# Ternary-weight feed-forward followed by windowed grouped-query attention for one layer

A Trainium2 kernel in raw Bass, and a series of changes to it. Each change is traced through the code, then its result is given.

The feed-forward part normalises 16 token tiles in four blocks, turns three weight matrices into ternary values, and then runs each tile through gate/up matmuls, an 8-bit rounding step, a down matmul and a sigmoid gate. All five engines run their own instruction streams, and counting semaphores order every hand-over between them. Per-tile buffers such as `inter`, `q8`, `q8_t` and `tile_gate` have two slots chosen by `ring`, and the gate and the up chunks each alternate between two PSUM banks, with two `relu` slots. The scalar, vector and tensor engines run ahead by one or two tiles, with a prologue, a `Fori` loop over tile pairs and a tail. The attention part then projects, rotates and scores blocks of 512 tokens in a loop over batch and key/value head.

## The inputs

The reference program's inputs, by name, type and shape:

~~~text
L0_attn_x: float32 [2, 1024, 512]
L0_attn_wq: float32 [512, 4096]
L0_attn_wk: float32 [512, 1024]
L0_attn_wv: float32 [512, 1024]
L0_attn_wo: float32 [4096, 512]
L0_ffn_w_gate: float32 [1376, 512]
L0_ffn_w_up: float32 [1376, 512]
L0_ffn_w_down: float32 [512, 1376]
L0_ffn_s_gate: float32 [1]
L0_ffn_s_up: float32 [1]
L0_ffn_s_down: float32 [1]
~~~

## The kernel

This version passes the check below. Parts that the changes do not touch are left out, as marked.

~~~python
import math
import concourse.bass as bass
from concourse import mybir
from concourse.alu_op_type import AluOpType as ALU
F32 = mybir.dt.float32
F32R = mybir.dt.float32r
BF16 = mybir.dt.bfloat16
U32 = mybir.dt.uint32
ACT = mybir.ActivationFunctionType
AX = mybir.AxisListType
P = 128
BATCH, SEQ, HID = 2, 1024, 512
HEADS, KV_HEADS, HD = 32, 8, 128
GROUP = HEADS // KV_HEADS
INTER = 1376
KT = HID // P
TILES = BATCH * SEQ // P
TPB = SEQ // P
BLK = 512
TPK = BLK // P
IT = (INTER + P - 1) // P
IPAD = IT * P
IREST = INTER - (IT - 1) * P
CHUNKS = [(0, 512), (512, 512), (1024, IPAD - 1024)]
NC = len(CHUNKS)
EPS = 1e-5
SQRT7 = math.sqrt(7.0)
MAGIC = 1.5 * 2.0**23
SM_SCALE = HD**-0.5
NEG = -3.0e38
ITERS = BATCH * KV_HEADS
PIECES = GROUP + GROUP + 2
def wait(eng, sem, value):
    if isinstance(value, int) and value <= 0:
        return
    eng.wait_ge(sem, value)
class Arena:
    def __init__(self, nc):
        self.nc, self.at = nc, (nc.sbuf_base + 63) // 64 * 64
    def tensor(self, name, shape, dtype):
        size = 2 if dtype == BF16 else 4
        for n in shape[1:]:
            size *= n
        t = self.nc.alloc_sbuf_tensor_at(name, shape, dtype, offset=self.at)
        self.at += (size + 63) // 64 * 64
        assert self.at <= self.nc.sbuf_usable_end, (name, self.at)
        return t
def build_kernel(nc, x, wq, wk, wv, wo, w_gate, w_up, w_down, scale_gate, scale_up, scale_down, rope, masks, out):
    arena = Arena(nc)
    banks = [nc.alloc_psum_tensor(f"bank{i}", [P, 512], F32) for i in range(8)]
# ... lines 51 to 54 left out
    g_dram = nc.dram_tensor("ffn_gate_scratch", [BATCH * SEQ, HID], F32, kind="Internal").ap()
# ... lines 56 to 60 left out
def norm_and_ffn(nc, arena, banks, x, w_gate, w_up, w_down, scale_gate, scale_up, scale_down, masks,
# ... lines 62 to 65 left out
    w_t = [arena.tensor(f"w_t{m}", [P, KT, IPAD], BF16) for m in range(2)]
    wd_t = arena.tensor("wd_t", [P, IT, HID], BF16)
    w_int = [arena.tensor(f"w_int{m}", [P, IT * HID], BF16) for m in range(2)]
    vq = arena.tensor("vq", [P, 2, HID], F32)
    qz = arena.tensor("qz", [P, 2, HID], BF16)
    unused = arena.tensor("unused", [P, 2, HID], BF16)
    stats = arena.tensor("stats", [P, TPK, 6], F32)
    mv = arena.tensor("mv", [P, TPK, 2], F32)
    rs = arena.tensor("rs", [P, 4, TPK], F32)
    abs_sum = arena.tensor("abs_sum", [P, TILES], F32)
    beta = arena.tensor("beta", [P, TILES], F32)
    xk = arena.tensor("xk", [P, TILES], F32)
    w_abs = arena.tensor("w_abs", [P, 3], F32)
    w_mean = arena.tensor("w_mean", [P, 3], F32)
    w_inv = arena.tensor("w_inv", [P, 3], F32)
    w_scale = arena.tensor("w_scale", [P, 3], F32)
    s_in = arena.tensor("s_in", [P, 3], F32)
    c_gate = arena.tensor("c_gate", [P, TILES], F32)
    tile_gate = arena.tensor("tile_gate", [P, 2], F32)
    c_up = arena.tensor("c_up", [P, TILES], F32)
    ones = arena.tensor("ones", [P, P], F32)
    gamma = arena.tensor("gamma", [P, 2], F32)
# ... lines 88 to 90 left out
    shared = arena.at
    xb = arena.tensor("xb", [P, 2, TPK, HID], F32)
    w_raw = [arena.tensor(f"w_raw{m}", [P, IT * HID], F32) for m in range(2)]
    arena.at = shared
    relu = arena.tensor("relu", [P, 2, 512], F32)
    inter = arena.tensor("inter", [P, 2, IPAD], F32)
    q8 = arena.tensor("q8", [P, 2, IPAD], BF16)
    q8_t = arena.tensor("q8_t", [P, 2, IT, P], BF16)
    ex = arena.tensor("ex", [P, HID], F32)
    gout = arena.tensor("gout", [P, 2, HID], F32)
    s_const, s_scale, s_pad, s_ones, s_ident = sem("s_const"), sem("s_scale"), sem("s_pad"), sem("s_ones"), sem("s_ident")
    s_x = [sem(f"s_x{i}") for i in range(2)]
    s_w = [sem(f"s_w{i}") for i in range(3)]
# ... lines 104 to 106 left out
    s_wabs, s_wsum, s_winv, s_wscaled, s_wint, s_wtr, s_wt = (
        sem(n) for n in ("s_wabs", "s_wsum", "s_winv", "s_wscaled", "s_wint", "s_wtr", "s_wt"))
    s_cgu, s_gu, s_relu, s_ug, s_inter, s_v8, s_q8, s_q8tr, s_q8t, s_down, s_exp, s_cd, s_g, s_gout = (
        sem(n) for n in ("s_cgu", "s_gu", "s_relu", "s_ug", "s_inter", "s_v8", "s_q8", "s_q8tr", "s_q8t", "s_down",
                         "s_exp", "s_cd", "s_g", "s_gout"))
    s_gout = [s_gout, sem("s_gout1")]
    s_den, s_tile_gate = sem("s_den"), sem("s_tile_gate")
    x_blocks = x.rearrange("b (k t p) n -> p (b k) t n", p=P, t=TPK)
    NB = TILES // TPK
    W_TR = [(m, i) for m in range(3) for i in range(0, IT, 2)]
    with nc.Block() as block:
        @block.sync
        def _(sp):
# ... lines 120 to 124 left out
            def load(m, w):
                raw = w_raw[m % 2][:, :].rearrange("p (t n) -> p t n", n=HID)
                sp.dma_start(raw[:, 0:IT - 1, :], w[0:(IT - 1) * P, :].rearrange("(t p) n -> p t n", p=P)).then_inc(s_w[m], 16)
                sp.dma_start(raw[0:IREST, IT - 1, :], w[(IT - 1) * P:INTER, :]).then_inc(s_w[m], 16)
            load(0, w_gate)
            load(1, w_up)
            for b in range(2, NB):
# ... lines 132 to 134 left out
                sp.dma_start(xb[:, b % 2, :, :], x_blocks[:, b, :, :]).then_inc(s_x[b % 2], 16)
            sp.wait_ge(s_pad, 3)
            sp.dma_start(w_raw[0][:, 0:KT * IPAD].rearrange("p (t n) -> p t n", n=IPAD)[:, :, 0:INTER],
                         w_down.rearrange("(t p) n -> p t n", p=P)).then_inc(s_w[2], 16)
            def store(t, ring):
                sp.wait_ge(s_g, t + 1)
                sp.dma_start(g_dram[bass.ds(t * P, P), :], gout[:, ring, :]).then_inc(s_gout[ring], 16)
            with sp.Fori(0, TILES // 2) as i:
                for ring in range(2):
                    store(2 * i + ring, ring)
            for ring in range(2):
                sp.wait_ge(s_gout[ring], 16 * (TILES // 2))
        @block.gpsimd
        def _(pool):
            pool.memset(ones[:, :], 1.0).then_inc(s_ones, 1)
            for m in range(3):
                if m == 2:
                    pool.wait_ge(s_wint, 1)
                    pool.memset(w_raw[0][:, 0:KT * IPAD].rearrange("p (t n) -> p t n", n=IPAD)[:, :, INTER:IPAD],
                                0.0).then_inc(s_pad, 1)
                pool.wait_ge(s_winv, m + 1)
                pool.wait_ge(s_w[m], 32 if m < 2 else 16)
                pool.wait_ge(s_pad, 3 if m == 2 else 2)
                raw = w_raw[m % 2]
                pool.tensor_scalar(raw[:, :], raw[:, :], w_inv[:, m:m + 1], MAGIC, ALU.mult, ALU.add).then_inc(s_wscaled, 1)
            def combine(t, ring):
                for c, (at, n) in enumerate(CHUNKS):
                    pool.wait_ge(s_ug, NC * t + c + 1)
                    part = inter[:, ring, at:at + n]
                    pool.tensor_tensor(part, part, relu[:, (NC * ring + c) % 2, 0:n], ALU.mult).then_inc(s_inter, 1)
            with pool.Fori(0, TILES // 2) as i:
                for ring in range(2):
                    combine(2 * i + ring, ring)
        @block.scalar
        def _(act):
            def norm_block(b):
                act.wait_ge(s_var, b + 1)
                act.activation(rs[:, 1, :], rs[:, 0, :], ACT.Sqrt).then_inc(s_root, 1)
                for j in range(TPK):
                    t = TPK * b + j
                    act.wait_ge(s_xn, t + 1)
                    wait(act, s_abs, t - 1)
                    act.activation(unused[:, t % 2, :], xb[:, b % 2, j, :], ACT.Abs,
                                   accum_out=abs_sum[:, t:t + 1]).then_inc(s_abs, 1)
                for j in range(TPK):
                    t = TPK * b + j
                    act.wait_ge(s_vq, t + 1)
                    wait(act, s_qt, t - 1)
                    act.wait_ge(s_abs, t + 1)
                    act.activation(qz[:, j % 2, :], vq[:, j % 2, :], ACT.Copy, bias=-MAGIC).then_inc(s_qz, 1)
                    act.wait_ge(s_xt, t + 1)
                    tok = (t % TPB) * P
                    act.activation(xn_hi[:, t // TPB, :, tok:tok + P],
                                   banks[t % 2][:, :].rearrange("p (k n) -> p k n", k=KT), ACT.Copy).then_inc(s_hi, 1)
            def abs_weights(m):
                act.wait_ge(s_w[m], 32 if m < 2 else 16)
                act.wait_ge(s_pad, 3 if m == 2 else 2)
                if m == 2:
                    act.wait_ge(s_wtr, IT // 2 + 1)
                act.activation(w_int[m % 2][:, :], w_raw[m % 2][:, :], ACT.Abs,
                               accum_out=w_abs[:, m:m + 1]).then_inc(s_wabs, 1)
            def round_weights(m):
                act.wait_ge(s_wscaled, m + 1)
                act.wait_ge(s_wabs, m + 1)
                act.activation(w_int[m % 2][:, :], w_raw[m % 2][:, :], ACT.Copy, bias=-MAGIC).then_inc(s_wint, 1)
            norm_block(0)
            abs_weights(0)
            norm_block(1)
            abs_weights(1)
            round_weights(0)
            norm_block(2)
            round_weights(1)
            norm_block(3)
            abs_weights(2)
            round_weights(2)
            def gate_up(t, ring):
                act.wait_ge(s_cgu, 1)
                act.activation(tile_gate[:, ring:ring + 1], c_gate[:, t:t + 1] if isinstance(t, int) else
                               c_gate[:, bass.ds(t, 1)], ACT.Copy).then_inc(s_tile_gate, 1)
                act.wait_ge(s_tile_gate, t + 1)
                for c, (at, n) in enumerate(CHUNKS):
                    k = NC * t + c
                    act.wait_ge(s_gu, k + 1)
                    wait(act, s_inter, k - 1)
                    act.activation(relu[:, (NC * ring + c) % 2, 0:n], banks[(NC * ring + c) % 2][:, 0:n], ACT.Relu,
                                   scale=tile_gate[:, ring:ring + 1]).then_inc(s_relu, 1)
            def quantise(t, ring):
                act.wait_ge(s_v8, t + 1)
                wait(act, s_q8tr, 2 * t - 2)
                act.activation(q8[:, ring, :], inter[:, ring, :], ACT.Copy, bias=-MAGIC).then_inc(s_q8, 1)
                for half in range(2):
                    n = 8 if half == 0 else IT - 8
                    act.wait_ge(s_q8tr, 2 * t + half + 1)
                    wait(act, s_down, t - 1)
                    src = banks[4 + half][:, :].bitcast(BF16)
                    act.activation(q8_t[:, ring, 8 * half:8 * half + n, :],
                                   src[:, 0:n * P].rearrange("p (i n) -> p i n", n=P), ACT.Copy).then_inc(s_q8t, 1)
            def sigmoid(t, ring):
                act.wait_ge(s_down, t + 1)
                act.wait_ge(s_cd, t + 1)
                wait(act, s_g, t)
                act.activation(ex[:, :], banks[6 + ring][:, :], ACT.Exp, scale=n_down[:, ring:ring + 1]).then_inc(s_exp, 1)
            gate_up(0, 0)
            gate_up(1, 1)
            quantise(0, 0)
            def tile_step(t, ring):
                gate_up(t + 2, ring)
                quantise(t + 1, 1 - ring)
                sigmoid(t, ring)
            tile_step(0, 0)
            tile_step(1, 1)
            with act.Fori(1, TILES // 2 - 1) as i:
                for ring in range(2):
                    tile_step(2 * i + ring, ring)
            quantise(TILES - 1, 1)
            sigmoid(TILES - 2, 0)
            sigmoid(TILES - 1, 1)
        @block.vector
        def _(dve):
            steps = [0]
            def link(ins):
                steps[0] += 1
                ins.then_inc(s_step, 1)
                dve.wait_ge(s_step, steps[0])
            for m in range(2):
                dve.memset(w_raw[m][IREST:P, (IT - 1) * HID:IT * HID], 0.0).then_inc(s_pad, 1)
            dve.wait_ge(s_const, 16)
            dve.tensor_copy(ident_bf[:, :], ident).then_inc(s_ident, 1)
            def norm_block(b):
                dve.wait_ge(s_x[b % 2], 16 * (b // 2 + 1))
                for j in range(TPK):
                    last = dve.bn_stats(stats[:, j, :], xb[:, b % 2, j, :])
                link(last)
                for j in range(TPK):
                    last = dve.bn_aggr(mv[:, j, :], stats[:, j, :])
                link(last)
                dve.tensor_scalar(rs[:, 0, :], mv[:, :, 1], EPS, None, ALU.add).then_inc(s_var, 1)
                dve.wait_ge(s_root, b + 1)
                link(dve.reciprocal(rs[:, 2, :], rs[:, 1, :]))
                link(dve.tensor_tensor(rs[:, 3, :], rs[:, 2, :], rs[:, 2, :], ALU.mult))
                link(dve.tensor_tensor(rs[:, 3, :], rs[:, 3, :], rs[:, 0, :], ALU.mult))
                link(dve.tensor_scalar(rs[:, 3, :], rs[:, 3, :], -0.5, 1.5, ALU.mult, ALU.add))
                link(dve.tensor_tensor(rs[:, 2, :], rs[:, 2, :], rs[:, 3, :], ALU.mult))
                for j in range(TPK):
                    xj = xb[:, b % 2, j, :]
                    dve.tensor_scalar(xj, xj, mv[:, j, 0:1], rs[:, 2, j:j + 1], ALU.subtract, ALU.mult).then_inc(s_xn, 1)
                dve.wait_ge(s_abs, TPK * (b + 1))
                cols = slice(TPK * b, TPK * (b + 1))
                link(dve.tensor_scalar(beta[:, cols], abs_sum[:, cols], 1.0 / HID, None, ALU.mult))
                link(dve.tensor_scalar(xk[:, cols], beta[:, cols], EPS, None, ALU.add))
                link(dve.reciprocal(xk[:, cols], xk[:, cols]))
                link(dve.tensor_scalar(xk[:, cols], xk[:, cols], SQRT7, None, ALU.mult))
                dve.wait_ge(s_xn, TPK * (b + 1))
                def scale_tile(j):
                    t = TPK * b + j
                    wait(dve, s_qz, t - 1)
                    dve.tensor_scalar(vq[:, j % 2, :], xb[:, b % 2, j, :], xk[:, t:t + 1], MAGIC,
                                      ALU.mult, ALU.add).then_inc(s_vq, 1)
                def split_tile(j):
                    t = TPK * b + j
                    tok = (t % TPB) * P
                    dve.wait_ge(s_hi, t + 1)
                    at = (slice(None), t // TPB, slice(None), slice(tok, tok + P))
                    dve.tensor_tensor(xn_lo[at], banks[t % 2][:, :].rearrange("p (k n) -> p k n", k=KT),
                                      xn_hi[at].bitcast(F32), ALU.subtract).then_inc(s_lo, 1)
                    dve.wait_ge(s_qt, t + 1)
                    dve.tensor_scalar(xq_t[:, :, t * P:(t + 1) * P],
                                      banks[2 + t % 2][:, 0:256].bitcast(BF16).rearrange("p (k n) -> p k n", k=KT),
                                      7.0, -8.0, ALU.min, ALU.max).then_inc(s_xq, 1)
                scale_tile(0)
                scale_tile(1)
                for j in range(TPK):
                    split_tile(j)
                    if j + 2 < TPK:
                        scale_tile(j + 2)
            def weight_scale(m):
                dve.wait_ge(s_wsum, m + 1)
                link(dve.tensor_scalar(w_mean[:, m:m + 1], banks[7][:, m:m + 1], 1.0 / (INTER * HID), None, ALU.mult))
                link(dve.tensor_scalar(w_inv[:, m:m + 1], w_mean[:, m:m + 1], EPS, None, ALU.add))
                dve.reciprocal(w_inv[:, m:m + 1], w_inv[:, m:m + 1]).then_inc(s_winv, 1)
                link(dve.tensor_tensor(w_scale[:, m:m + 1], w_mean[:, m:m + 1], s_in[:, m:m + 1], ALU.mult))
            def ternary(k):
                m, i = W_TR[k]
                n = min(2, IT - i)
                dve.wait_ge(s_wtr, k + 1)
                src = banks[4 + k % 2][:, :].bitcast(BF16)[:, 0:n * 4 * P]
                if m < 2:
                    dst = w_t[m][:, :, i * P:(i + n) * P].rearrange("p k (i n) -> p i k n", n=P)
                    src = src.rearrange("p (i k n) -> p i k n", i=n, k=KT)
                else:
                    dst, src = wd_t[:, i:i + n, :], src.rearrange("p (i n) -> p i n", n=HID)
                dve.tensor_scalar(dst, src, 1.0, -1.0, ALU.min, ALU.max).then_inc(s_wt, 1)
            norm_block(0)
# ... lines 328 to 332 left out
            norm_block(3)
            for k in range(2 * (IT // 2 + 1)):
                ternary(k)
            weight_scale(2)
            dve.tensor_scalar(c_up[:, :], beta[:, :], w_scale[:, 1:2], None, ALU.mult)
            dve.tensor_scalar(c_gate[:, :], beta[:, :], w_scale[:, 0:1], None, ALU.mult).then_inc(s_cgu, 1)
            dve.wait_ge(s_cgu, 1)
            for k in range(2 * (IT // 2 + 1), len(W_TR)):
                ternary(k)
            def up_gate(t, ring):
                for c, (at, n) in enumerate(CHUNKS):
                    k = NC * t + c
                    dve.wait_ge(s_relu, k + 1)
                    wait(dve, s_q8, t - 1)
                    dve.scalar_tensor_tensor(inter[:, ring, at:at + n], banks[2 + (NC * ring + c) % 2][:, 0:n],
                                             c_up[:, t:t + 1] if isinstance(t, int) else c_up[:, bass.ds(t, 1)],
                                             relu[:, (NC * ring + c) % 2, 0:n], ALU.mult, ALU.mult).then_inc(s_ug, 1)
            base = [steps[0]]
            SMALL = 5
            def scales(t, ring):
                count = [0]
                def link_tile(ins):
                    count[0] += 1
                    ins.then_inc(s_step, 1)
                    dve.wait_ge(s_step, base[0] + SMALL * t + count[0])
# ... lines 358 to 370 left out
            def silu(t, ring):
# ... lines 372 to 375 left out
                dve.wait_ge(s_den, 2 * t + 2)
                if isinstance(t, int):
                    wait(dve, s_gout[ring], 16 * (t // 2))
                else:
                    dve.wait_ge(s_gout[ring], 16 * (t // 2))
                dve.scalar_tensor_tensor(gout[:, ring, :], banks[6 + ring][:, :], c_down[:, ring:ring + 1], ex[:, :],
# ... lines 382 to 385 left out
            scales(1, 1)
            def tile_step(t, ring):
                silu_first = t
                up_gate(t + 2, ring)
                silu(silu_first, ring)
                scales(t + 2, ring)
            tile_step(0, 0)
            tile_step(1, 1)
            with dve.Fori(1, TILES // 2 - 1) as i:
                for ring in range(2):
                    tile_step(2 * i + ring, ring)
            silu(TILES - 2, 0)
            silu(TILES - 1, 1)
        @block.tensor
        def _(pe):
# ... lines 401 to 403 left out
            def norm_block(b):
                for j in range(TPK):
                    t = TPK * b + j
                    pe.wait_ge(s_xn, t + 1)
                    wait(pe, s_lo, t - 1)
                    for k in range(KT):
                        last = pe.transpose(banks[t % 2][:, k * P:(k + 1) * P], xb[:, b % 2, j, k * P:(k + 1) * P], ident)
                    last.then_inc(s_xt, 1)
                    pe.wait_ge(s_qz, t + 1)
                    wait(pe, s_xq, t - 1)
                    for k in range(KT):
                        last = pe.transpose(banks[2 + t % 2][:, 0:256].bitcast(BF16)[:, k * P:(k + 1) * P],
                                            qz[:, j % 2, k * P:(k + 1) * P], ident_bf[:, :])
                    last.then_inc(s_qt, 1)
            def sum_weights(m):
                pe.wait_ge(s_wabs, m + 1)
                pe.matmul(banks[7][:, m:m + 1], ones[:, :], w_abs[:, m:m + 1], start=True, stop=True).then_inc(s_wsum, 1)
            def transpose_weights(k):
# ... lines 422 to 424 left out
                dst = banks[4 + k % 2][:, :].bitcast(BF16)
                for n in range(min(2, IT - i)):
                    for q in range(4):
                        if m < 2:
                            src = w_int[m][:, (i + n) * HID + q * P:(i + n) * HID + (q + 1) * P]
                        else:
                            src = w_int[0][:, q * IPAD + (i + n) * P:q * IPAD + (i + n + 1) * P]
                        last = pe.transpose(dst[:, (4 * n + q) * P:(4 * n + q + 1) * P], src, ident_bf[:, :])
                last.then_inc(s_wtr, 1)
            norm_block(0)
            sum_weights(0)
            norm_block(1)
            sum_weights(1)
            norm_block(2)
            norm_block(3)
            for k in range(2 * (IT // 2 + 1)):
                transpose_weights(k)
            sum_weights(2)
            for k in range(2 * (IT // 2 + 1), len(W_TR)):
                transpose_weights(k)
            pe.wait_ge(s_xq, TILES)
            pe.wait_ge(s_lo, TILES)
            pe.wait_ge(s_wt, len(W_TR))
            def gate_up(t, ring):
                for c, (at, n) in enumerate(CHUNKS):
                    k = NC * t + c
                    slot = (NC * ring + c) % 2
                    wait(pe, s_relu, k - 1)
                    wait(pe, s_ug, k - 1)
                    for m in range(2):
                        for q in range(KT):
                            lhs = xq_t[:, q, t * P:(t + 1) * P] if isinstance(t, int) else xq_t[:, q, bass.ds(t * P, P)]
                            last = pe.matmul(banks[2 * m + slot][:, 0:n], lhs, w_t[m][:, q, at:at + n],
                                             start=(q == 0), stop=(q == KT - 1))
                    last.then_inc(s_gu, 1)
            def transpose_q8(t, ring):
                pe.wait_ge(s_q8, t + 1)
                wait(pe, s_q8t, 2 * t)
                for half in range(2):
                    for i in range(8 * half, min(IT, 8 * half + 8)):
                        dst = banks[4 + half][:, :].bitcast(BF16)
                        last = pe.transpose(dst[:, (i % 8) * P:(i % 8 + 1) * P], q8[:, ring, i * P:(i + 1) * P], ident_bf[:, :])
                    last.then_inc(s_q8tr, 1)
            def down(t, ring):
                pe.wait_ge(s_q8t, 2 * t + 2)
                wait(pe, s_g, t - 1)
                for i in range(IT):
                    last = pe.matmul(banks[6 + ring][:, :], q8_t[:, ring, i, :], wd_t[:, i, :],
                                     start=(i == 0), stop=(i == IT - 1))
                last.then_inc(s_down, 1)
            gate_up(0, 0)
            gate_up(1, 1)
            transpose_q8(0, 0)
            down(0, 0)
            def tile_step(t, ring):
                gate_up(t + 2, ring)
                transpose_q8(t + 1, 1 - ring)
                down(t + 1, 1 - ring)
            tile_step(0, 0)
            tile_step(1, 1)
            with pe.Fori(1, TILES // 2 - 1) as i:
                for ring in range(2):
                    tile_step(2 * i + ring, ring)
            transpose_q8(TILES - 1, 1)
            down(TILES - 1, 1)
def attention(nc, arena, banks, x, wq, wk, wv, wo, rope, xn_hi, xn_lo, const, g_dram, out):
    sem = nc.alloc_semaphore
    ident, on_or_before, after, after_t = (const[:, i, :] for i in range(4))
    QK = GROUP + 1
    w_hi = arena.tensor("w_hi", [P, GROUP + 2, KT, HD], F32R)
    w_lo = arena.tensor("w_lo", [P, GROUP + 2, KT, HD], F32R)
    wo_hi = arena.tensor("wo_hi", [P, GROUP, HID], F32R)
    wo_lo = arena.tensor("wo_lo", [P, GROUP, HID], F32R)
    raw = arena.tensor("raw", [P, 2, HID], F32)
    acc = arena.tensor("acc", [P, TPB, HID], F32)
    q_hi = arena.tensor("q_hi", [P, 2, GROUP, BLK], F32R)
    q_lo = arena.tensor("q_lo", [P, 2, GROUP, BLK], F32R)
    k_hi = arena.tensor("k_hi", [P, SEQ], F32R)
    k_lo = arena.tensor("k_lo", [P, SEQ], F32R)
    v_t = arena.tensor("v_t", [P, BLK], F32)
    v = arena.tensor("v", [P, TPB, HD], F32)
    prob = arena.tensor("prob", [P, 2, GROUP, P], F32)
    pt = arena.tensor("pt", [P, 2, GROUP, P], F32)
    o_hi = arena.tensor("o_hi", [P, GROUP, P], F32R)
    o_lo = arena.tensor("o_lo", [P, GROUP, P], F32R)
    rot_a = arena.tensor("rot_a", [P, 2, BLK], F32)
    rot_b = arena.tensor("rot_b", [P, 2, BLK], F32)
    cos_sin = arena.tensor("cos_sin", [P, 2, SEQ], F32)
    neg = arena.tensor("neg", [P, P], F32)
    negmax = arena.tensor("negmax", [P, 2, GROUP], F32)
    rowsum = arena.tensor("rowsum", [P, 2, GROUP], F32)
    rinv = arena.tensor("rinv", [P, 2, GROUP], F32)
    end = arena.at
    arena.at = (nc.sbuf_base + 63) // 64 * 64
    x_out = arena.tensor("x_out", [P, TPB, HID], F32)
    arena.at = (nc.sbuf_base + 63) // 64 * 64 + BATCH * KT * SEQ * 4
    g_out = arena.tensor("g_out", [P, TPB, HID], F32)
    arena.at = end
    bank_s = [banks[0], banks[1]]
    bank_pt, bank_pv, bank_wo, bank_vt = banks[2], banks[3], banks[4], banks[5]
    bank_chunk = [banks[6], banks[7]]
    s_rope, s_neg = sem("s_rope"), sem("s_neg")
    s_wload = [sem("s_wload0"), sem("s_wload1")]
    s_whi, s_wlo = sem("s_whi"), sem("s_wlo")
    s_chunk, s_swap, s_rot_a, s_rot_b, s_rot, s_qkhi, s_qklo = (
        sem(n) for n in ("s_chunk", "s_swap", "s_rot_a", "s_rot_b", "s_rot", "s_qkhi", "s_qklo"))
    s_vcopy, s_vt, s_v = sem("s_vcopy"), sem("s_vt"), sem("s_v")
    s_scores, s_cur, s_merged, s_negmax, s_shift, s_pexp, s_sum, s_rinv, s_prob = (
# ... lines 533 to 536 left out
    def heads(t):
        return t.rearrange("p (h n) -> p h n", h=GROUP)
    def over_heads(m):
        return m.unsqueeze(1).to_broadcast([P, GROUP, P])
    def over_keys(v4):
        return v4.unsqueeze(2).to_broadcast([P, GROUP, P])
    NCH = GROUP + 2
    V = GROUP + 1
    def halves(s):
        order = [(c, h) for c in range(NCH) for h in range(2)]
        flat = [(2, *order[0])] + [(2, *o) for o in order[1:4]] + [(1, *o) for o in order[4:]]
        slots = {2: [None, None, flat[0]], 3: flat[1:4], 0: flat[4:7], 1: flat[7:10]}
        slots[2][0:2] = flat[10:12]
        return slots[s]
    def finished(s, place):
        ahead, c, h = halves(s)[place]
        return (ahead, c) if h == 1 else None
    SPLIT_AT = {0: [0], 1: [1], 2: [2], 3: [3], 4: [4], 5: [5]}
    def loops(eng, body):
        body(0, False)
        with eng.Fori(1, ITERS - 1) as it:
            body(it, False)
        body(ITERS - 1, True)
    def wq_piece(kv, c):
        w, head = ((wk, kv), *[(wq, kv * GROUP + i) for i in range(GROUP)], (wv, kv))[c]
        return w.rearrange("(k p) n -> p k n", p=P)[:, :, bass.ds(head * HD, HD)]
    with nc.Block() as block:
        @block.sync
        def _(sp):
            sp.dma_start(cos_sin[:, :, :], rope).then_inc(s_rope, 16)
            def load(count, ring, src, dst):
                wait(sp, s_wlo, count - 1)
                sp.dma_start(dst, src).then_inc(s_wload[ring], 16)
            for c in range(NCH):
                load(c, c % 2, wq_piece(0, c), raw[:, c % 2, :].rearrange("p (k n) -> p k n", k=KT))
            def body(it, last):
                kv = it % KV_HEADS
                for h in range(GROUP):
                    load(NCH + PIECES * it + h, h % 2, wo[bass.ds((kv * GROUP + h) * HD, HD), :], raw[:, h % 2, :])
                if not last:
                    kv_next = (it + 1) % KV_HEADS
                    for c in range(NCH):
                        load(NCH + PIECES * it + GROUP + c, c % 2, wq_piece(kv_next, c),
                             raw[:, c % 2, :].rearrange("p (k n) -> p k n", k=KT))
            def load_tail(b):
                sp.wait_ge(s_chunk, NCH * 2 * KV_HEADS)
                wait(sp, s_out, 16 * b)
                rows = lambda a: a.rearrange("(b t p) n -> b p t n", b=BATCH, p=P)
                sp.dma_start(x_out[:, :, :], x[b, :, :].rearrange("(t p) n -> p t n", p=P)).then_inc(s_tail, 16)
                sp.dma_start(g_out[:, :, :], rows(g_dram)[b, :, :, :]).then_inc(s_tail, 16)
            def store_tail(b):
                sp.wait_ge(s_final, TPB * (b + 1))
                sp.dma_start(out[b, :, :].rearrange("(t p) n -> p t n", p=P), g_out[:, :, :]).then_inc(s_out, 16)
            body(0, False)
            with sp.Fori(1, KV_HEADS) as it:
                body(it, False)
            load_tail(0)
            body(KV_HEADS, False)
            store_tail(0)
            with sp.Fori(KV_HEADS + 1, ITERS - 1) as it:
                body(it, False)
            body(ITERS - 1, True)
# ... lines 599 to 602 left out
        def _(pe):
            pe.wait_ge(s_rope, 16)
            def project(it, block, par, c, half):
                bank = bank_chunk[c % 2]
                n = NCH * block + c
                if half == 0:
                    if c in (0, 1):
                        before = c + GROUP
                        if before == V:
                            wait(pe, s_vcopy, block)
                        else:
                            wait(pe, s_swap, 2 * QK * block)
                            wait(pe, s_rot_a, QK * block)
                    else:
                        wait(pe, s_swap, 2 * (QK * block + c - 1))
                        wait(pe, s_rot_a, QK * block + c - 1)
# ... lines 619 to 621 left out
                for k in range(2 * half, 2 * half + 2):
                    for i, (w, xn) in enumerate(((w_hi, xn_hi), (w_hi, xn_lo), (w_lo, xn_hi))):
                        rhs = xn[:, batch, k, cols] if isinstance(batch, int) else \
                            xn[:, bass.ds(batch, 1), k, cols].rearrange("p a n -> p (a n)")
                        last = pe.matmul(bank[:, :], w[:, c, k, :], rhs,
                                         start=(k == 0 and i == 0), stop=(k == KT - 1 and i == 2))
                if half == 1:
                    last.then_inc(s_chunk, 1)
            def transpose_v(block):
                wait(pe, s_vcopy, block + 1)
                wait(pe, s_v, block)
                for i in range(TPK):
                    last = pe.transpose(bank_vt[:, i * P:(i + 1) * P], v_t[:, i * P:(i + 1) * P], ident)
                last.then_inc(s_vt, 1)
            def scores(tile, block, j):
# ... lines 637 to 639 left out
                first = j == 0
                keys = slice(j * P, (j + 1) * P) if first else slice((j - 1) * P, (j + 1) * P)
                n = P if first else 2 * P
                par, t = j // TPK % 2, j % TPK
                for h in range(GROUP):
# ... lines 645 to 649 left out
            def body(it, last_it):
                for j in range(TPB):
                    tile, s = TPB * it + j, j % TPK
                    block = 2 * it + j // TPK
                    def piece(place):
                        ahead, c, half = halves(s)[place]
                        b = block + ahead
                        nxt = j // TPK + ahead
                        if nxt >= 2 and last_it:
                            return
                        project(it if nxt < 2 else it + 1, b, nxt % 2, c, half)
                    pe.wait_ge(s_prob, tile + 1)
                    wait(pe, s_ptc, tile)
# ... lines 663 to 704 left out
        def _(act):
            def swap(block, par, c):
                r, slot = QK * block + c, (par + c) % 2
                act.wait_ge(s_chunk, NCH * block + c + 1)
                wait(act, s_rot, r - 1)
                half = HD // 2
                act.activation(rot_b[0:half, slot, :], bank_chunk[c % 2][half:P, :], ACT.Copy).then_inc(s_swap, 1)
                act.activation(rot_b[half:P, slot, :], bank_chunk[c % 2][0:half, :], ACT.Copy).then_inc(s_swap, 1)
            def high(block, par, c):
                r, slot = QK * block + c, (par + c) % 2
                act.wait_ge(s_rot, r + 1)
                if c == 0:
                    wait(act, s_scores, TPK * block - 3)
                    dst = k_hi[:, par * BLK:(par + 1) * BLK]
                else:
                    wait(act, s_scores, TPK * (block - 1))
                    dst = q_hi[:, par, c - 1, :]
                act.activation(dst, rot_a[:, slot, :], ACT.Copy).then_inc(s_qkhi, 1)
            def copy_v(block):
                act.wait_ge(s_chunk, NCH * (block + 1))
                wait(act, s_vt, block)
                act.activation(v_t[:, :], bank_chunk[V % 2][:, :], ACT.Copy).then_inc(s_vcopy, 1)
            def place_v(block, par):
                wait(act, s_vt, block + 1)
                wait(act, s_pv, TPK * block - 3)
                act.activation(v[:, par * TPK:(par + 1) * TPK, :],
                               bank_vt[:, :].rearrange("p (t n) -> p t n", n=HD), ACT.Copy).then_inc(s_v, 1)
            def split(count, ring, uses, dst):
                if isinstance(count, int):
                    act.wait_ge(s_wload[ring], 16 * (count // 2 + 1))
                else:
                    act.wait_ge(s_wload[ring], (count // 2 + 1) * 16)
                wait(act, *uses)
                act.activation(dst, raw[:, ring, :], ACT.Copy).then_inc(s_whi, 1)
            def copy_current(tile, j):
                act.wait_ge(s_scores, tile + 1)
                wait(act, s_ptr, tile - 1)
                for b in range(2):
                    src = bank_s[b][:, :].rearrange("p (h s n) -> p h s n", h=2, s=2)[:, :, 1, :]
                    act.activation(prob[:, j % 2, 2 * b:2 * b + 2, :], src, ACT.Copy).then_inc(s_cur, 1)
            def exponential(tile, j):
                act.wait_ge(s_shift, tile + 1)
                act.activation(prob[:, j % 2, :, :], prob[:, j % 2, :, :], ACT.Exp, scale=SM_SCALE).then_inc(s_pexp, 1)
            def flat(w, c):
                return w[:, c, :, :].rearrange("p k n -> p (k n)")
            def body(it, last_it):
                for j in range(TPB):
                    tile, s = TPB * it + j, j % TPK
                    block = 2 * it + j // TPK
                    def chunk(place, step):
# ... lines 755 to 760 left out
                        if c == V:
                            if step == 0:
                                copy_v(block + ahead)
                        else:
                            (swap, high)[step](block + ahead, nxt % 2, c)
                    if j == 0:
# ... lines 767 to 803 left out
        def _(dve):
            dve.memset(neg[:, :], NEG).then_inc(s_neg, 1)
            def rotate_a(block, par, c):
                r, slot = QK * block + c, (par + c) % 2
                dve.wait_ge(s_swap, 2 * (r + 1))
                wait(dve, s_qklo, r - 1)
                dve.tensor_tensor(rot_a[:, slot, :], bank_chunk[c % 2][:, :], cos_sin[:, 0, par * BLK:(par + 1) * BLK],
                                  ALU.mult).then_inc(s_rot_a, 1)
            def rotate(block, par, c):
                r, slot = QK * block + c, (par + c) % 2
                dve.wait_ge(s_rot_b, r + 1)
                dve.wait_ge(s_rot_a, r + 1)
                dve.tensor_tensor(rot_a[:, slot, :], rot_a[:, slot, :], rot_b[:, slot, :], ALU.add).then_inc(s_rot, 1)
            def merge(tile, j):
                cur = prob[:, j % 2, :, :]
                copied = 2 * (tile + 1) if isinstance(tile, int) else dve.to_reg(2 * (tile + 1))
                dve.wait_ge(s_neg, 1)
                dve.wait_ge(s_cur, copied)
                for b in range(2):
                    mask = after_t.bitcast(U32).unsqueeze(1).to_broadcast([P, 2, P])
                    if j % TPB == 0:
                        src = neg[:, :].unsqueeze(1).to_broadcast([P, 2, P])
                    else:
                        src = bank_s[b][:, :].rearrange("p (h s n) -> p h s n", h=2, s=2)[:, :, 0, :]
                    last = dve.copy_predicated(prob[:, j % 2, 2 * b:2 * b + 2, :], mask, src)
# ... lines 829 to 832 left out
            def sums(tile, j):
                dve.wait_ge(s_pexp, tile + 1)
                dve.tensor_reduce(rowsum[:, j % 2, :], prob[:, j % 2, :, :], AX.X, ALU.add).then_inc(s_sum, 1)
                dve.wait_ge(s_sum, tile + 1)
                wait(dve, s_prob, tile - 1)
                dve.reciprocal(rinv[:, j % 2, :], rowsum[:, j % 2, :]).then_inc(s_rinv, 1)
# ... lines 839 to 842 left out
                    def chunk(place, step):
                        if finished(s, place) is None:
                            return
                        ahead, c = finished(s, place)
                        nxt = j // TPK + ahead
                        if c == V or (nxt >= 2 and last_it):
                            return
                        (rotate_a, rotate)[step](block + ahead, nxt % 2, c)
# ... lines 851 to 886 left out
        def _(pool):
            def rotate_b(block, par, c):
                r, slot = QK * block + c, (par + c) % 2
                pool.wait_ge(s_swap, 2 * (r + 1))
                pool.tensor_tensor(rot_b[:, slot, :], rot_b[:, slot, :], cos_sin[:, 1, par * BLK:(par + 1) * BLK],
                                   ALU.mult).then_inc(s_rot_b, 1)
            def low(block, par, c):
                r, slot = QK * block + c, (par + c) % 2
                pool.wait_ge(s_qkhi, r + 1)
                if c == 0:
                    hi, lo = (t[:, par * BLK:(par + 1) * BLK] for t in (k_hi, k_lo))
                else:
                    hi, lo = (t[:, par, c - 1, :] for t in (q_hi, q_lo))
                pool.tensor_tensor(lo, rot_a[:, slot, :], hi.bitcast(F32), ALU.subtract).then_inc(s_qklo, 1)
            def split(count, ring, hi, lo):
                pool.wait_ge(s_whi, count + 1)
                pool.tensor_tensor(lo, raw[:, ring, :], hi.bitcast(F32), ALU.subtract).then_inc(s_wlo, 1)
            def shift(tile, j):
                pool.wait_ge(s_negmax, tile + 1)
                cur = prob[:, j % 2, :, :]
                pool.tensor_tensor(cur, cur, over_keys(negmax[:, j % 2, :]), ALU.add).then_inc(s_shift, 1)
            def normalise(tile, j):
                pool.wait_ge(s_rinv, tile + 1)
                cur = prob[:, j % 2, :, :]
                pool.tensor_tensor(cur, cur, over_keys(rinv[:, j % 2, :]), ALU.mult).then_inc(s_prob, 1)
            def flat(w, c):
                return w[:, c, :, :].rearrange("p k n -> p (k n)")
# ... lines 914 to 917 left out
                    def chunk(place, step):
                        if finished(s, place) is None:
                            return
                        ahead, c = finished(s, place)
                        nxt = j // TPK + ahead
                        if c == V or (nxt >= 2 and last_it):
                            return
                        (rotate_b, low)[step](block + ahead, nxt % 2, c)
# ... lines 926 to 941 left out
            def clear(j):
                pool.memset(acc[:, j, :], 0.0).then_inc(s_clear, 1)
# ... lines 944 to 977 left out
_INS = ['L0_attn_x', 'L0_attn_wq', 'L0_attn_wk', 'L0_attn_wv', 'L0_attn_wo', 'L0_ffn_w_gate', 'L0_ffn_w_up',
        'L0_ffn_w_down', 'L0_ffn_s_gate', 'L0_ffn_s_up', 'L0_ffn_s_down']
def kernel(**inputs):
# ... lines 981 to 993 left out
    for name, a in [(n, inputs[n]) for n in _INS] + [("rope", rope), ("masks", masks)]:
        a = _np.ascontiguousarray(a)
        arrays[f"in_{name}_dram"] = a
        args.append(nc.dram_tensor(f"in_{name}_dram", a.shape, _mybir.dt.from_np(a.dtype), kind="ExternalInput").ap())
    shape = (BATCH, SEQ, HID)
    args.append(nc.dram_tensor("out_0_dram", shape, _mybir.dt.float32, kind="ExternalOutput").ap())
# ... lines 1000 to 1003 left out
~~~

## The check

Each version is built for the chip and then run in the instruction-level simulator with its race detector on. The run must end, and the outputs must be finite and agree with the reference within bounds. A version can fail by a data race (a PSUM bank conflict among them), a semaphore race, a deadlock, NaN or inf, wrong values, a read of memory that it has not written, or a refusal by the build. The simulator fills memory that was never written with NaN and refuses most reads of bytes that still belong to an earlier tile.

## Change 1, to the kernel above

~~~diff
--- before.py
+++ after.py
@@ -237,15 +237,12 @@
             gate_up(0, 0)
             gate_up(1, 1)
             quantise(0, 0)
-            def tile_step(t, ring):
-                gate_up(t + 2, ring)
-                quantise(t + 1, 1 - ring)
-                sigmoid(t, ring)
-            tile_step(0, 0)
-            tile_step(1, 1)
-            with act.Fori(1, TILES // 2 - 1) as i:
+            with act.Fori(0, TILES // 2 - 1) as i:
                 for ring in range(2):
-                    tile_step(2 * i + ring, ring)
+                    t = 2 * i + ring
+                    gate_up(t + 2, ring)
+                    quantise(t + 1, 1 - ring)
+                    sigmoid(t, ring)
             quantise(TILES - 1, 1)
             sigmoid(TILES - 2, 0)
             sigmoid(TILES - 1, 1)
@@ -476,15 +473,12 @@
             gate_up(1, 1)
             transpose_q8(0, 0)
             down(0, 0)
-            def tile_step(t, ring):
-                gate_up(t + 2, ring)
-                transpose_q8(t + 1, 1 - ring)
-                down(t + 1, 1 - ring)
-            tile_step(0, 0)
-            tile_step(1, 1)
-            with pe.Fori(1, TILES // 2 - 1) as i:
+            with pe.Fori(0, TILES // 2 - 1) as i:
                 for ring in range(2):
-                    tile_step(2 * i + ring, ring)
+                    t = 2 * i + ring
+                    gate_up(t + 2, ring)
+                    transpose_q8(t + 1, 1 - ring)
+                    down(t + 1, 1 - ring)
             transpose_q8(TILES - 1, 1)
             down(TILES - 1, 1)
 def attention(nc, arena, banks, x, wq, wk, wv, wo, rope, xn_hi, xn_lo, const, g_dram, out):
~~~

The change removes the peeled `tile_step(0, 0)` and `tile_step(1, 1)` on the scalar and tensor engines and starts both `Fori` loops at 0. Two things are to be checked: whether the register-valued waits on `s_q8tr`, `s_down` and `s_g` hold correct, non-negative thresholds when `i` is 0, and whether the loops with their prologue and tail cover each tile once, with the right ring.

With `i` in a register, `wait` no longer returns early for `value <= 0` but issues `eng.wait_ge`. At `i` = 0, `ring` = 0, `quantise(t + 1, 1 - ring)` waits for `s_q8tr` at 2·1 − 2 = 0 and `s_down` at 0, `sigmoid(t, ring)` waits for `s_g` at 0, and `down(t + 1, 1 - ring)` waits for `s_g` at 0. A counter at 0 meets each of these. At `ring` = 1 the same four are 2, 1, 1 and 1. The others are positive: `gate_up(2)` starts at k = 6, so its `k - 1` waits are 5 to 7. No threshold is negative, and each equals the integer that the peeled call used.

`Fori(0, TILES // 2 - 1)` makes 7 trips, t = 0 to 13. The scalar engine does `gate_up` 0, 1 and 2–15, `quantise` 0, 1–14 and 15, `sigmoid` 0–13, 14 and 15. The tensor engine does `gate_up` 0–15 and `transpose_q8` and `down` 0, 1–14 and 15. Tile t + 2 has parity `ring` and tile t + 1 has parity `1 - ring`, so every slot and bank index matches its tile.

Verdict: it passes the check.

Result: the version passed the check.

## Change 2, to the kernel above

~~~diff
--- before.py
+++ after.py
@@ -217,7 +217,7 @@
                     act.wait_ge(s_gu, k + 1)
                     wait(act, s_inter, k - 1)
                     act.activation(relu[:, (NC * ring + c) % 2, 0:n], banks[(NC * ring + c) % 2][:, 0:n], ACT.Relu,
-                                   scale=tile_gate[:, ring:ring + 1]).then_inc(s_relu, 1)
+                                   scale=c_gate[:, t:t + 1] if isinstance(t, int) else c_gate[:, bass.ds(t, 1)]).then_inc(s_relu, 1)
             def quantise(t, ring):
                 act.wait_ge(s_v8, t + 1)
                 wait(act, s_q8tr, 2 * t - 2)
@@ -237,15 +237,12 @@
             gate_up(0, 0)
             gate_up(1, 1)
             quantise(0, 0)
-            def tile_step(t, ring):
-                gate_up(t + 2, ring)
-                quantise(t + 1, 1 - ring)
-                sigmoid(t, ring)
-            tile_step(0, 0)
-            tile_step(1, 1)
-            with act.Fori(1, TILES // 2 - 1) as i:
+            with act.Fori(0, TILES // 2 - 1) as i:
                 for ring in range(2):
-                    tile_step(2 * i + ring, ring)
+                    t = 2 * i + ring
+                    gate_up(t + 2, ring)
+                    quantise(t + 1, 1 - ring)
+                    sigmoid(t, ring)
             quantise(TILES - 1, 1)
             sigmoid(TILES - 2, 0)
             sigmoid(TILES - 1, 1)
~~~

The change makes the `Relu` activation take its scale straight from `c_gate` instead of `tile_gate`, and starts the scalar engine's `Fori` at 0 without peeled tiles. Two things are to be checked: whether `activation` reads column `t` of `c_gate` when the scale's offset is held in a register, and whether the waits in `quantise` and `sigmoid` have valid thresholds when `i` is 0.

In the loop, `gate_up` receives t + 2 as a register expression and the scale becomes `c_gate[:, bass.ds(t, 1)]`, one fp32 column of the `[P, TILES]` tensor. The `Copy` into `tile_gate` already addresses its input by that expression, and `up_gate` on the vector engine passes `c_up[:, bass.ds(t, 1)]` as a per-partition scalar. The Trainium skill's ScalarE page gives scale as an immediate or a `[128,1]` pointer operand, so the register only supplies that pointer's offset. Indices run 0–15 over 16 columns. The vector engine writes all of `c_gate` once, with `.then_inc(s_cgu, 1)`, and `act.wait_ge(s_cgu, 1)` opens each `gate_up`. No printed line rewrites it, so the scale is the value that was copied before.

At `i` = 0, `ring` = 0, `quantise(1, 1)` waits for `s_q8tr` at 0 and `s_down` at 0, then `s_q8tr` at 3 and 4; `sigmoid(0, 0)` waits for `s_g` at 0. At `ring` = 1 the first two and `s_g` are 2, 1 and 1. Zero is met at once and nothing is negative. Seven trips give t = 0–13, and the tail quantises 15 and finishes 14 and 15.

Verdict: it passes the check.

Result: the version passed the check.

## Change 3, on top of change 2

~~~diff
--- before.py
+++ after.py
@@ -217,7 +217,7 @@
                     act.wait_ge(s_gu, k + 1)
                     wait(act, s_inter, k - 1)
                     act.activation(relu[:, (NC * ring + c) % 2, 0:n], banks[(NC * ring + c) % 2][:, 0:n], ACT.Relu,
-                                   scale=c_gate[:, t:t + 1] if isinstance(t, int) else c_gate[:, bass.ds(t, 1)]).then_inc(s_relu, 1)
+                                   scale=tile_gate[:, ring:ring + 1]).then_inc(s_relu, 1)
             def quantise(t, ring):
                 act.wait_ge(s_v8, t + 1)
                 wait(act, s_q8tr, 2 * t - 2)
~~~

The change makes the `Relu` activation in `gate_up` take its scale from `tile_gate[:, ring:ring + 1]` again instead of a column of `c_gate`. Two things are to be checked: whether the wait on `s_tile_gate` orders each copy into `tile_gate` before the activations that read it, and whether a column of `tile_gate` is rewritten only after the activations of tile `t - 2` have read it.

`gate_up(t, ring)` issues the `Copy` into `tile_gate[:, ring:ring + 1]` with `.then_inc(s_tile_gate, 1)`, once per tile in order 0–15. The next line, `act.wait_ge(s_tile_gate, t + 1)`, needs exactly t + 1 completions. The VectorE page of the Trainium skill reports a ScalarE accumulator output used as the next op's `scale` being read stale without a semaphore. Here the wait stands between the `Copy` and all three `Relu` activations, so they read the finished column.

Column `ring` is next written by the `Copy` of tile t + 2, and `gate_up` for tile t + 1 runs before it. Its last chunk has k = 3(t + 1) + 2 and waits for `s_inter` at k − 1 = 3t + 4. To raise `s_inter` that far, Pool must have passed `pool.wait_ge(s_ug, NC * t + c + 1)` for all of tile t, up to 3t + 3. The vector engine raises `s_ug` only after `dve.wait_ge(s_relu, k + 1)`, and `s_relu` is raised by each finished `Relu`. All three readers of tile t are therefore done before the rewrite. For tile 2 the prologue's `gate_up(1, 1)` waits for `s_inter` at 4, and tile 0 needs 3.

Verdict: it passes the check.

Result: the version passed the check.
